# A change to a kernel

A Trainium2 kernel in raw Bass. Each change is traced through the code before it is run; then its result is given, and at the end why.

## The inputs

From the reference program:

~~~python
kernel_name = 'mk_adaln_d1_jaxref_r4_5ee368'
~~~

The reference program's inputs, by name, type and shape:

~~~text
L0_attn_x: float32 [4, 512, 512]
L0_attn_wq: float32 [512, 3072]
L0_attn_wkv_a: float32 [512, 192]
L0_attn_wkv_b: float32 [128, 4096]
L0_attn_wo: float32 [2048, 512]
L0_ffn_wa: float32 [512, 16]
L0_ffn_rg: float32 [16, 512, 256]
L0_ffn_rgb: float32 [16, 256]
L0_ffn_rw1: float32 [16, 512, 256]
L0_ffn_rb1: float32 [16, 256]
L0_ffn_rw2: float32 [16, 256, 512]
L0_ffn_rb2: float32 [16, 512]
L0_ffn_sg: float32 [2, 512, 256]
L0_ffn_sgb: float32 [2, 256]
L0_ffn_sw1: float32 [2, 512, 256]
L0_ffn_sb1: float32 [2, 256]
L0_ffn_sw2: float32 [2, 256, 512]
L0_ffn_sb2: float32 [2, 512]
L0_c: float32 [4, 512]
L0_wmod: float32 [512, 3072]
~~~

## The kernel

This version passes the check below. Parts that the changes do not touch are left out, as marked.

~~~python
from contextlib import ExitStack
import numpy as np
import concourse.bass as bass
from concourse import mybir
ALU = mybir.AluOpType
ACT = mybir.ActivationFunctionType
AX = mybir.AxisListType
F32 = mybir.dt.float32
F32R = mybir.dt.float32r
BF16 = mybir.dt.bfloat16
I32 = mybir.dt.int32
U32 = mybir.dt.uint32
B, S, D = 4, 512, 512
H, NOPE, ROPE, VD, LORA = 16, 128, 64, 128, 128
E, SH, F = 16, 2, 256
P = 128
DC = D // P
FC = F // P
TB = S // P
# ... lines 20 to 25 left out
TOP = 2
PB = P
NBLK = (B * S * TOP - E) // PB + E
# ... lines 29 to 33 left out
    def __init__(self, eng, sem, base=0):
        self.eng, self.sem, self.base, self.n = eng, sem, base, 0
# ... lines 36 to 41 left out
class Kernel:
    def __init__(self, nc, ctx, ins, out):
# ... lines 44 to 54 left out
        self.mhl_d = d("mhl_d", [H // 2, P, 2, 2, D], F32)
        self.w1s_d = d("w1s_d", [NE, P, DC, 2, 2 * F], F32)
        self.w2s_d = d("w2s_d", [NE, P, FC, 2, D], F32)
# ... lines 58 to 64 stand in the diff
    def ps(self, name, shape, dt, ctx):
        return ctx.enter_context(self.nc.psum_tensor(name, shape, dt))
    def sem(self, name):
        self.sems.append(self.nc.alloc_semaphore(name=name))
        return self.sems[-1]
# ... lines 70 to 81 left out
class Front:
    def __init__(self, K, ctx):
        sb = lambda n, s, d: K.sb(n, s, d, ctx)
# ... lines 85 to 94 left out
    def stats(self, nc, dve, b, x, seen):
# ... lines 96 to 101 left out
        dve.sem_inc(self.step_v, 1)
# ... lines 103 to 106 left out
        nc.vector.tensor_scalar(self.ve[:, :], self.mv[:, :, 1], EPS, None, ALU.add).then_inc(self.var_ok, 1)
    def norm(self, nc, dve, b, x):
        dve.wait_ge(self.rstd_ok, b + 1)
        for t in range(TB):
            m = nc.vector.tensor_scalar(x[:, t], x[:, t], self.mv[:, t, 0:1], self.rs[:, t:t + 1], ALU.subtract, ALU.mult)
# ... lines 112 to 115 left out
class Batch:
# ... lines 117 to 129 left out
        self.K = K
    def load_w(self, sp, g, u):
        sp.dma_start(self.wqk[:, u].rearrange("p s c n -> p (s c n)").bitcast(F32),
                     self.K.wqk_d[bass.ds(g % H, 1)].rearrange("a p s c n -> p (a s c n)")).then_inc(self.w_in[u], 16)
    def load_q(self, sp, g, u):
        sp.dma_start(self.qpe[:, u].bitcast(F32), self.K.qpe_d.rearrange("b g (h r) k n -> (b g h) (r k) n", r=HALF)[bass.ds(g, 1)]
                     .rearrange("a p n -> p (a n)")).then_inc(self.q_in[u], 16)
    def raw(self, sp, b, e, q, shared):
        g_, w_, d_ = ("sg", "sw1", "sw2") if shared else ("rg", "rw1", "rw2")
        one = bass.ds(e, 1)
# ... lines 140 to 154 left out
        sb = lambda n, s, d: K.sb(n, s, d, ctx)
# ... lines 156 to 167 left out
def stage_front(K, N, X, A, W, modcol):
# ... lines 169 to 181 left out
    with ExitStack() as ctx:
        sb = lambda n, s, d: K.sb(n, s, d, ctx)
# ... lines 184 to 191 left out
        hf = N.acc[:, 0:2]
        cf = N.acc[:, 2]
        kr = N.acc[:, 3]
        qc = N.t[:, :, :].rearrange("p (a b) n -> p a b n", a=2)
        qr = N.h[:, :, :].rearrange("p (a b) n -> p a b n", a=2)
        tab = N.rows
        cs, csg = N.t[0:B, 0], N.t[0:B, 1]
        maskf = N.acc[:, 3, 0:P]
# ... lines 200 to 225 left out
        def sync(sp):
# ... lines 227 to 287 left out
            sp.dma_start(N.rows[:, :, :], K.ins["c_rope"].rearrange("a p n -> p a n")).then_inc(t_in, 16)
# ... lines 289 to 332 left out
        def gpsimd(pool):
            def add(b, g):
                pool.wait_ge(q_rd, b * NG + g + 3)
                nc.gpsimd.tensor_tensor(qr[:, g % 2, 0], qc[:, 0, 0], qc[:, 1, 1], ALU.subtract)
                nc.gpsimd.tensor_tensor(qr[:, g % 2, 1], qc[:, 0, 1], qc[:, 1, 0], ALU.add).then_inc(rot, 1)
# ... lines 338 to 355 left out
        def scalar(act):
# ... lines 357 to 392 left out
            for u in range(2):
                act.sem_inc(out_h[u], 16)
                act.sem_inc(out_q[u], 16)
            act.sem_inc(out_k, KST)
            act.sem_inc(out_c, 16)
# ... lines 398 to 442 left out
        def vector(dve):
# ... lines 444 to 451 left out
            def h_whole_low(b, c):
                v = b % 2
                dve.wait_ge(h_hi, b * DC + c + 1)
                nc.vector.tensor_scalar(hf[:, c % 2], px[:, c % 2], mc[:, v, 1, c:c + 1], mc[:, v, 0, c:c + 1],
                                        ALU.mult, ALU.add).then_inc(h_full, 1)
# ... lines 457 to 464 left out
            def mod_row(v):
# ... lines 466 to 469 left out
                if v == 4:
                    nc.vector.tensor_scalar(m, pr, 1.0, None, ALU.add).then_inc(mod_ev, 1)
# ... lines 472 to 482 left out
                dve.sem_inc(mod_ok, 1)
# ... lines 484 to 486 left out
            def rope_key(b):
# ... lines 488 to 491 left out
                nc.vector.tensor_tensor(qc[0:ROPE, 1, 0], pc[ROPE:P, 1], tab[ROPE:P, 3], ALU.mult).then_inc(k_rd, 1)
                dve.wait_ge(k_rd, b + 2)
                nc.vector.tensor_tensor(kr, qc[:, 0, 0], qc[:, 1, 0], ALU.add).then_inc(k_rot, 1)
# ... lines 495 to 508 left out
            dve.sem_inc(q_rd, 2)
            for credit in (r_lo, k_rd, rot):
                dve.sem_inc(credit, 1)
            dve.wait_ge(silu, 1)
            nc.vector.tensor_tensor(csg, csg, cs, ALU.mult).then_inc(silu, 1)
# ... lines 514 to 528 left out
            nc.vector.tensor_scalar(W.mrow[:, 1], pm[0:B], 1.0, None, ALU.add).then_inc(row_ok, 1)
# ... lines 530 to 677 left out
class SecondNorm:
    def __init__(self, K, ctx):
        self.K = K
        sb = lambda n, s, d: K.sb(n, s, d, ctx)
        self.acc = sb("n_acc", [P, TB, D], F32)
        self.x = sb("n_x", [P, TB, D], F32)
        self.t = sb("n_t", [P, TB, D], F32)
        self.h_w = sb("n_h", [P, TB, RW], F32)
        self.rows_w = sb("n_rows", [P, 4, RW], F32)
        self.h, self.rows = self.h_w[:, :, 0:D], self.rows_w[:, :, 0:D]
# ... lines 688 to 697 left out
        self.h2_out, self.base_out, self.xs_zero = s("n_h2_out"), s("n_base_out"), s("n_xs_zero")
        self.named = s("n_named")
    def prepare(self, pool):
# ... lines 701 to 710 left out
        nc.gpsimd.memset(self.acc[:, :, :], 0.0).then_inc(self.acc_used, 1)
# ... lines 712 to 717 left out
        K = self.K
# ... lines 719 to 721 left out
    def steps(self, pool, b, n, base, freed=None, ready=None):
        K, nc, tt = self.K, self.K.nc, self.K.nc.gpsimd.tensor_tensor
# ... lines 724 to 726 left out
        def tiles(out, a, b_, op, sem):
            for i in range(0, TB, size):
                ins = tt(out[:, i:i + size], a[:, i:i + size], b_(i), op)
                if sem is ch.sem:
                    ins.then_inc(sem, 1)
                    ch.n += 1
            if sem is ch.sem:
# ... lines 734 to 738 left out
        tiles(t, self.acc, row(0), ALU.mult, ch.sem)
        if freed is None:
            nc.gpsimd.memset(self.acc[:, :, :], 0.0).then_inc(self.acc_used, 1)
        else:
            pool.sem_inc(freed, 1)
# ... lines 744 to 746 left out
        for i in range(TB):
            nc.gpsimd.tensor_scalar(self.h[:, i], self.x[:, i], self.mv[:, i, 0:1], self.rs[:, i:i + 1],
                                    ALU.subtract, ALU.mult).then_inc(ch.sem, 1)
            ch.n += 1
        pool.wait_ge(ch.sem, ch.base + ch.n)
        tiles(h, h, row(2), ALU.mult, ch.sem)
        tiles(h, h, row(1), ALU.add, ch.sem)
        if ready is None:
            pool.dma_start(K.h2_d[b * S:(b + 1) * S].rearrange("(t p) n -> p t n", p=P), h[:, :, :]).then_inc(self.h2_out, 16)
        else:
            pool.sem_inc(ready, 1)
        tiles(t, h, lambda i: self.b2[:, :].unsqueeze(1).broadcast_to([P, size, D]), ALU.add, ch.sem)
        tiles(x, x, row(3), ALU.mult, ch.sem)
        tiles(base, x, tile_of(t), ALU.add, ch.sem)
# ... lines 761 to 764 left out
    def stats(self, dve, n, fresh=True):
# ... lines 766 to 770 left out
        dve.sem_inc(self.step, 1)
# ... lines 772 to 774 left out
        nc.vector.tensor_scalar(self.ve[:, :], self.mv[:, :, 1], EPS, None, ALU.add).then_inc(self.var_ok, 1)
def stage_attention(K, N, X, A, front, rotated, mask_z):
# ... lines 777 to 784 left out
    with ExitStack() as ctx:
        sb = lambda n, s, d: K.sb(n, s, d, ctx)
# ... lines 787 to 797 left out
        acc = N.acc
# ... lines 799 to 861 left out
        with nc.Block() as block:
            @block.sync
            def _(sp):
# ... lines 865 to 867 left out
                def load_m(n, v):
                    sp.dma_start(mh[:, v].rearrange("p u s n -> p (u s n)").bitcast(F32),
                                 K.mhl_d[bass.ds(n % PAIRS, 1)].rearrange("a p u s n -> (a p) (u s n)")).then_inc(mh_in[v], 16)
                def keep(b, e, q):
                    one, o = bass.ds(e, 1), q % 2 * (D // 2)
# ... lines 873 to 926 left out
            def _(pool):
# ... lines 928 to 946 left out
                pool.sem_inc(landed_h, 1)
                pool.wait_ge(b_in[1], 32)
                pool.sem_inc(landed, 1)
                for r in range(0, NBLK, TB):
# ... lines 951 to 960 stand in the diff
                    if b + 1 < B:
                        pool.wait_ge(qp, H * b)
# ... lines 963 to 965 left out
                    pool.sem_inc(landed_c, 1)
                    if b + 1 < B:
                        pool.wait_ge(h_in[(b + 1) % 2], 16 * (b // 2 + 1))
                        pool.sem_inc(landed_h, 1)
                        pool.wait_ge(b_in[(b + 1) % 2], 32 * (b // 2 + 1))
                        pool.sem_inc(landed, 1)
# ... lines 972 to 980 left out
            def _(act):
# ... lines 982 to 993 left out
                def o_high(g, n, s, fresh):
                    act.wait_ge(pv, g + 1)
                    if not fresh:
                        act.wait_ge(ot, n * 4 - 3)
                    nc.scalar.activation(oT[:, s, 0], psY[:, :], ACT.Copy).then_inc(o_hi, 1)
                def p_high(g):
                    for k, (src, dst, _) in enumerate(groups):
                        act.wait_ge(pt, g * 3 + k + 1)
                        nc.scalar.activation(pT[:, 0, dst], src, ACT.Copy).then_inc(p_hi, 1)
# ... lines 1003 to 1025 left out
                for b in range(2):
                    act.sem_inc(ws_out[b], 32)
# ... lines 1028 to 1032 left out
            def _(dve):
                front_vector(dve)
                for landed_ in (landed_h, landed, landed_c):
                    dve.sem_inc(landed_, 1)
                for credit in (o_lo, p_lo):
                    dve.sem_inc(credit, 1)
                dve.sem_inc(ac, TB)
# ... lines 1040 to 1042 left out
                def softmax(g, between):
                    for i in range(TB):
                        dve.wait_ge(sc, g * 4 + max(i + 1, 2))
                        dve.sem_inc(step_d, 1)
                        w = (i + 1) * P
                        nc.vector.tensor_tensor_reduce(out=pr[i], in0=score[i][:, 0:w], in1=mask[:, S - w:S], scale=-1.0,
                                                       scalar=3e38, op0=ALU.add, op1=ALU.min,
# ... lines 1050 to 1053 left out
                def q_low(g):
                    dve.wait_ge(q_hi, g + 1)
                    nc.vector.scalar_tensor_tensor(out=qT[:, 1], in0=psX[:, :], scalar=SCALE, in1=qT[:, 0].bitcast(F32),
                                                   op0=ALU.mult, op1=ALU.subtract).then_inc(q_lo, 1)
# ... lines 1058 to 1060 left out
                def p_low(g):
                    for k, (src, dst, _) in enumerate(groups):
                        dve.wait_ge(p_hi, g * 3 + k + 1)
                        nc.vector.tensor_tensor(pT[:, 1, dst], src, pT[:, 0, dst].bitcast(F32), ALU.subtract).then_inc(p_lo, 1)
# ... lines 1065 to 1067 left out
                def add_out(n, t, src=psZ[:, :]):
# ... lines 1069 to 1072 left out
                    nc.vector.tensor_tensor(acc[:, t], src, acc[:, t], ALU.add).then_inc(ac, 1)
                def pair(n, v, early, last, phase, norm):
                    for u in range(2):
# ... lines 1076 to 1091 left out
                        if norm is not None:
# ... lines 1093 to 1101 left out
            def _(pe):
                def qproj(g, u, transposed):
# ... lines 1104 to 1106 left out
                    h_ = lambda c, s: hT[:, bass.ds((g // H) % 2, 1), c, s].rearrange("p a n -> p (a n)")
                    split3(nc, psX[:, :], [(wqk[:, u, 0, c], wqk[:, u, 1, c], h_(c, 0), h_(c, 1))
                                           for c in range(DC)]).then_inc(qp, 1)
                def scores(g, u):
# ... lines 1111 to 1113 left out
                    for i in range(TB):
# ... lines 1115 to 1117 left out
                        k_ = lambda src, s: src[:, bass.ds((g // H) % 2, 1), s, 0:w].rearrange("p a n -> p (a n)")
# ... lines 1119 to 1136 left out
                def transposes(g):
                    pe.wait_ge(nr, g * 4 + 4)
                    for k, (dst, _, parts) in enumerate(groups):
                        for j, o in parts:
                            for i in range(j, TB):
                                m = nc.tensor.transpose(dst[:, o + (i - j) * P:o + (i - j + 1) * P],
                                                        pr[i][:, j * P:(j + 1) * P], K.ident[:, :])
                        m.then_inc(pt, 1)
                def output(n, v, t, dst=psZ[:, :], ahead=0):
# ... lines 1146 to 1149 left out
                    split3(nc, dst, [(oT[:, v * 2 + u, 0, q], oT[:, v * 2 + u, 1, q], mh[:, v, u, 0], mh[:, v, u, 1])
# ... lines 1151 to 1170 left out
                pe.sem_inc(ot, 1)
# ... lines 1172 to 1177 left out
def stage_ffn(K, N):
    nc = K.nc
    NU = SH * FC
    LAST = B - 1
    RS = 3
    XS = 4
    NS = E + E * E + NBLK + P
    JL = NBLK // XS
    with ExitStack() as ctx:
        sb = lambda n, s, d, c=ctx: K.sb(n, s, d, c)
# ... lines 1188 to 1193 left out
        got = ring1[:, 0:RS].rearrange("p r c s n -> p (r c s) n").bitcast(F32)
        ys = sb("s_y", [P, 2, D], F32)
        with ExitStack() as own:
            lt = sb("s_lt", [2 * E, S], F32, own)
        oh = sb("s_oh", [P, XS, P], F32R)
        with ExitStack() as own:
            hx = sb("s_hx", [P, 2, TB, RW], F32, own)
        with ExitStack() as own:
            xT = sb("s_xT", [P, 2, 2, DC, PB], F32R, own)
            eT = sb("s_eT", [P, 2, 2, FC, PB], F32R, own)
            bs = sb("s_bs", [P, 2, 2 * F], F32R, own)
        at = sb("s_at", [P, 2 * TB, D], F32)
        sb("s_tail", [P, 2 * TB * EXT], F32)
        bst = lt[0:2 * SH, 0:F]
        bT = sb("s_bT", [P, FC, 2 * SH], F32)
        waf = sb("s_waf", [P, DC, E], F32)
# ... lines 1210 to 1216 stand in the diff
        sel = sb("s_sel", [P, NBLK], F32)
        row = sb("s_row", [P, 2], F32)
        tri, ones = sb("s_tri", [P, P], BF16), sb("s_ones", [P, P], BF16)
        mb = sb("s_mb", [P, NT, E], BF16)
        m1, m2, mt = sb("s_m1", [P, NT], F32), sb("s_m2", [P, NT], F32), sb("s_mt", [P, NT], F32)
        cnti = sb("s_cnti", [P, 2, E], I32)
        nb, first, base = sb("s_nb", [P, E], F32), sb("s_first", [P, E], F32), sb("s_base", [P, E], F32)
        bef = sb("s_bef", [P, 2, NBLK], F32)
        bt = N.acc
        small = N.rows[:, 0, 0:NS]
        trif = N.rows[:, 1, 0:P]
        braw = N.rows[0:48, 2:4]
        xg = N.rows_w
        free = N.t[:, :, :].rearrange("p t n -> p (t n)")
        wide = lambda n: free[:, n * NT * E:(n + 1) * NT * E].rearrange("p (t e) -> p t e", e=E)
# ... lines 1232 to 1238 stand in the diff
        blk = small[:, E + E * E:E + E * E + NBLK]
# ... lines 1240 to 1246 stand in the diff
        px = K.ps("s_px", [P, S], F32, ctx)
        pl = K.ps("s_pl", [P, S], F32, ctx)
        pr, pn = pl[:, 0:NT * E], pl[:, NT * E:NT * E + E]
        py = pl[:, 0:FC * PB]
        pgf = pg[:, :, :, :].rearrange("p a b n -> p (a b) n")
        sem = lambda n: K.sem("s_" + n)
        many = lambda n, c: [K.sem(f"s_{n}{i}") for i in range(c)]
        hx_in, sw1_in, sw2_in, wa_in = many("hx_in", 2), many("sw1_in", SH), many("sw2_in", SH), sem("wa_in")
        bt_in, bt_out, c_in, br_in = sem("bt_in"), sem("bt_out"), sem("c_in"), sem("br_in")
# ... lines 1256 to 1260 left out
        sh_o, base_ok = sem("sh_o"), sem("base_ok")
        dch, sig, mb_ok, ranks, zero = sem("dch"), sem("sig"), sem("mb_ok"), sem("ranks"), sem("zero")
        pos_ok, tab_ok = sem("pos_ok"), sem("tab_ok")
        xs_out = many("xs_out", B)
        pre1_in, pre2_in, rw1_in, rw2_in = many("pre1_in", RS), many("pre2_in", RS), many("rw1_in", RS), many("rw2_in", RS)
        landed1, landed2 = sem("landed1"), sem("landed2")
        x_in, tr, x_hi, x_lo = many("x_in", XS), sem("tr"), sem("x_hi"), sem("x_lo")
# ... lines 1268 to 1277 stand in the diff
        def blocks(eng, step):
            for u in range(XS):
                step(0, u)
            with eng.Fori(1, JL - 1) as j:
                for u in range(XS):
                    step(j, u)
            for j in (JL - 1, JL):
                for u in range(XS):
                    if j * XS + u < NBLK:
                        step(j, u)
        def left(j, u, n):
# ... lines 1289 to 1296 stand in the diff
                def rows(b, s):
                    sp.dma_start(hx[:, s, :, 0:D], K.h2_d[b * S:(b + 1) * S].rearrange("(t p) n -> p t n", p=P)).then_inc(hx_in[s], 16)
                def weights(dst1, dst2, e, s1, s2):
                    if dst1 is not None:
                        sp.dma_start(dst1.rearrange("p c s n -> p (c s n)").bitcast(F32),
                                     K.w1s_d[e].rearrange("p c s n -> p (c s n)")).then_inc(s1, 16)
                    if dst2 is not None:
                        sp.dma_start(dst2.rearrange("p f s n -> p (f s n)").bitcast(F32),
                                     K.w2s_d[e].rearrange("p f s n -> p (f s n)")).then_inc(s2, 16)
                def sums(b):
# ... lines 1307 to 1313 stand in the diff
                sp.dma_start(bst[SH:2 * SH], K.ins["L0_ffn_sb1"]).then_inc(wa_in, 16)
                weights(w1[:, 0], None, E, sw1_in[0], None)
                rows(1, 1)
                sp.wait_ge(x_t, DC)
                rows(2, 0)
                weights(w1[:, 1], None, E + 1, sw1_in[1], None)
                for e in range(SH):
                    weights(None, w2[:, e], E + e, None, sw2_in[e])
                sp.wait_ge(acc_free, 1)
                sums(0)
# ... lines 1324 to 1330 stand in the diff
                for p in (0, 32):
                    for n, (name, o) in enumerate((("rgb", 0), ("rb1", F))):
# ... lines 1333 to 1335 left out
                sp.wait_ge(bt_out, 16)
                sums(1)
# ... lines 1338 to 1340 left out
                rows(0, 0)
                keep(1)
                sp.wait_ge(bt_out, 32)
                sums(2)
# ... lines 1345 to 1347 left out
                for b in range(B):
                    sp.dma_start(gb4[:, b], K.mod_d[b:b + 1, 0:D].broadcast_to([P, D])).then_inc(g4_in, 16)
# ... lines 1350 to 1353 left out
                sp.sem_inc(landed1, 1)
                sp.wait_ge(pre2_in[0], 16)
                sp.sem_inc(landed2, 1)
                keep(2)
                for e in range(1, RS):
                    sp.wait_ge(pre1_in[e], 16)
                    sp.sem_inc(landed1, 1)
                    sp.wait_ge(pre2_in[e], 16)
                    sp.sem_inc(landed2, 1)
                sp.wait_ge(tab_ok, 1)
                sp.sem_inc(step_p, 1)
                def expert(e, i, s):
                    sp.wait_ge(oo, sp.value_load(lead[0:1, bass.ds(e - 2, 1)], min_val=1, max_val=NBLK))
                    sp.sem_inc(step_p, 1)
                    sp.dma_start(ring1[:, s].rearrange("p c s n -> p (c s n)").bitcast(F32),
                                 K.w1s_d[bass.ds(e, 1)].rearrange("a p c s n -> (a p) (c s n)")).then_inc(rw1_in[s], 16)
                    sp.dma_start(ring2[:, s].rearrange("p f s n -> p (f s n)").bitcast(F32),
                                 K.w2s_d[bass.ds(e, 1)].rearrange("a p f s n -> (a p) (f s n)")).then_inc(rw2_in[s], 16)
                    sp.wait_ge(rw1_in[s], i * 16)
                    sp.sem_inc(landed1, 1)
                    sp.wait_ge(rw2_in[s], i * 16)
                    sp.sem_inc(landed2, 1)
                with sp.Fori(1, E // RS) as i:
                    for s in range(RS):
# ... lines 1378 to 1388 stand in the diff
                sp.wait_ge(o_out, 16 * NT)
            @block.gpsimd
            def _(pool):
# ... lines 1392 to 1394 left out
                pool.sem_inc(base3, 1)
                def spread(b, src):
                    for t in range(TB):
                        for k in range(TOP):
                            n = b * TB + t
                            pool.indirect_dma_start(out=K.xs_d, out_offset=bass.IndirectOffsetOnAxis(ap=pos[:, k, n:n + 1], axis=0),
                                                    in_=src[:, t], in_offset=None).then_inc(xs_out[b], 16)
# ... lines 1402 to 1410 left out
                for b in range(B):
                    pool.wait_ge(xs_out[b], 16 * TB * TOP)
# ... lines 1413 to 1421 stand in the diff
                load_x(2, 2)
                load_x(3, 3)
                pool.wait_ge(last_out, 16)
                pool.wait_ge(bt_out, 16 * LAST)
                def step(j, u):
                    k = j * XS + u
                    if left(j, u, XS):
                        pool.wait_ge(meta_ok, k + 1)
                        pool.sem_inc(step_q, 1)
# ... lines 1431 to 1443 stand in the diff
                def h_high(b, c):
                    act.wait_ge(x_t, turn(c, b) + 1)
                    nc.scalar.activation(hT[:, b, c, 0], spot(c, b), ACT.Copy).then_inc(h_hi, 1)
                def logits(b):
                    act.wait_ge(lg, b + 1)
                    src = px if b == LAST else po[:, 0]
# ... lines 1450 to 1493 left out
                def one_hot(k, u):
                    nc.scalar.activation(oh[:, u], sel[:, bass.ds(k, 1)].broadcast_to([P, P]), ACT.Copy).then_inc(oh_ok, 1)
# ... lines 1496 to 1507 left out
                def step(j, u):
                    k = j * XS + u
                    if left(j, u, 1):
                        if past(j, u, 1):
                            act.wait_ge(fo, k)
                        x_high(k + 1, u + 1)
                    if past(j, u, 2):
                        act.wait_ge(oo, k - 1)
                    if left(j, u, 2):
                        one_hot(k + 2, (u + 2) % XS)
# ... lines 1518 to 1520 left out
                    if not past(j, u, 1):
# ... lines 1522 to 1524 left out
                act.wait_ge(oo, NBLK)
# ... lines 1526 to 1529 left out
            def _(dve):
                over = lambda a: a.unsqueeze(2).broadcast_to([P, NT, E])
                under = lambda a: a.unsqueeze(1).broadcast_to([P, NT, E])
                tt_, v = nc.vector.tensor_tensor, nc.vector
                ch = Chain(dve, dch)
                def h_low(b, c):
                    dve.wait_ge(h_hi, turn(c, b) + 1)
                    tt_(hT[:, b, c, 1], spot(c, b), hT[:, b, c, 0].bitcast(F32), ALU.subtract).then_inc(h_lo, 1)
                def times(b, m):
# ... lines 1539 to 1541 left out
                    v.scalar_tensor_tensor(out=ys[:, m % 2], in0=pg[:, m % 2, 1], scalar=bT[:, m % FC, SH + m // FC:SH + m // FC + 1],
                                           in1=ys[:, m % 2], op0=ALU.add, op1=ALU.mult).then_inc(y_ok, 1)
                def y_low(b, m):
                    dve.wait_ge(y_hi, b * NU + m + 1)
                    tt_(yT[:, m, 1], ys[:, m % 2], yT[:, m, 0].bitcast(F32), ALU.subtract).then_inc(y_lo, 1)
                def update(b, t):
                    n = b * TB + t
                    dst = bt[:, t] if b < LAST else N.x[:, t]
                    if t == 0:
# ... lines 1551 to 1557 stand in the diff
                    if hot is oh1:
                        dve.wait_ge(c_in, 48)
                        dve.wait_ge(sig, 1)
                        ch.after(v.tensor_copy(tri[:, :], trif))
                    ch.after(v.tensor_reduce(m[:, :], af, AX.X, ALU.max))
                    ch.after(tt_(t1, af, over(m[:, :]), ALU.is_equal))
                    ch.after(tt_(t1, t1, under(rev), ALU.mult))
                    ch.after(v.tensor_reduce(mt[:, :], t1, AX.X, ALU.max))
                    ch.after(tt_(hot, t1, over(mt[:, :]), ALU.is_equal))
                    ch.after(v.tensor_scalar(ext[:, :, 1 if hot is oh1 else 2], mt[:, :], -1.0, float(E), ALU.mult, ALU.add))
                    if hot is oh1:
                        flat = lambda a: a.rearrange("p t e -> p (t e)")
                        ch.after(v.scalar_tensor_tensor(out=flat(af), in0=flat(hot), scalar=-2.0, in1=flat(af),
                                                        op0=ALU.mult, op1=ALU.add))
                    else:
                        tt_(mb[:, :, :], oh1, oh2, ALU.add).then_inc(mb_ok, 1)
                def bases():
                    dve.wait_ge(ranks, 1)
                    ch.after(v.tensor_scalar(cnti[:, 0], pn, 1.0, float(PB - 1), ALU.max, ALU.add))
                    ch.after(v.tensor_scalar(cnti[:, 1], cnti[:, 0], PB.bit_length() - 1, None, ALU.logical_shift_right))
                    ch.after(v.tensor_copy(nb[:, :], cnti[:, 1]))
                    ch.after(tt_(tt, before, nb[:, :].unsqueeze(1).broadcast_to([P, E, E]), ALU.mult))
                    ch.after(v.tensor_reduce(first[:, :], tt, AX.X, ALU.add))
                    ch.after(v.tensor_scalar(base[:, :], first[:, :], float(PB), None, ALU.mult))
                    ch.after(tt_(rank, pr.rearrange("p (t e) -> p t e", e=E), under(base[:, :]), ALU.add))
                def places():
                    for k, hot in enumerate((oh1, oh2)):
                        ch.after(tt_(t1, rank, hot, ALU.mult))
                        ch.after(v.tensor_reduce(mt[:, :], t1, AX.X, ALU.add))
                        ch.after(v.tensor_copy(pos[:, k], mt[:, :]))
                    for b, dst in ((2, hx[:, 0]), (1, hx[:, 1]), (LAST, N.h_w)):
                        label(b, dst)
                    dve.sem_inc(pos_ok, 1)
                def label(b, dst):
                    ch.after(v.tensor_copy(dst[:, :, D:RW], ext[:, b * TB:(b + 1) * TB]))
                def shares():
                    ch.after(tt_(mt[:, :], m1[:, :], m2[:, :], ALU.add))
                    ch.after(v.reciprocal(mt[:, :], mt[:, :]))
                    ch.after(tt_(ext[:, :, 3], m1[:, :], mt[:, :], ALU.mult))
                    ch.after(tt_(ext[:, :, 4], m2[:, :], mt[:, :], ALU.mult))
                    ch.after(v.tensor_scalar(ext[:, :, 0], count[:, 0:NT], float(P), row[:, 0:1], ALU.mult, ALU.add))
                def spans():
                    ch.after(v.tensor_copy(lead[:, :], first[:, :]))
                    ch.after(tt_(first[:, :], first[:, :], nb[:, :], ALU.add))
                    ch.after(tt_(cmp, first[:, :].unsqueeze(1).broadcast_to([P, NBLK, E]),
                                 blk.unsqueeze(2).broadcast_to([P, NBLK, E]), ALU.is_le))
                def tables():
                    ch.after(v.tensor_reduce(bef[:, 0], cmp, AX.X, ALU.add))
                    ch.after(v.tensor_reduce(bef[:, 1], cmp[:, :, RS - 1::RS], AX.X, ALU.add))
                    ch.after(v.tensor_scalar(bef[:, 0], bef[:, 0], float(E - 1), None, ALU.min))
                    ch.after(v.tensor_scalar(be1[:, :], bef[:, 0], 1.0, None, ALU.add))
                    ch.after(v.scalar_tensor_tensor(out=slot[:, :], in0=bef[:, 1], scalar=-float(RS), in1=bef[:, 0],
                                                    op0=ALU.mult, op1=ALU.add))
                    ch.after(v.tensor_scalar(row[:, 1:2], row[:, 0:1], -32.0, None, ALU.add))
# ... lines 1612 to 1614 left out
                    dve.sem_inc(tab_ok, 1)
                v.memset(wa[:, :, 2 * E:P].bitcast(U32), 0).then_inc(wa_zero, 1)
                tt_(two[:, :], K.ident[0:2 * E, 0:E], K.ident[0:2 * E, E:2 * E], ALU.add)
# ... lines 1618 to 1620 left out
                tt_(wa[:, :, E:2 * E], waf[:, :, :], wa[:, :, 0:E].bitcast(F32), ALU.subtract).then_inc(wa_ok, 1)
                dve.wait_ge(bias_t, 1)
                v.tensor_copy(bT[:, :, :], po[:, 0, 0:FC * 2 * SH].rearrange("p (f a) -> p f a", f=FC)).then_inc(bias_ok, 1)
# ... lines 1624 to 1647 left out
                for m in range(NU):
# ... lines 1649 to 1655 left out
                    elif m == 3:
# ... lines 1657 to 1659 left out
                        dve.sem_inc(ext_ok, 1)
# ... lines 1661 to 1668 left out
                def x_low(k, u):
                    dve.wait_ge(x_hi, k + 1)
                    tt_(xT[:, u % 2, 1], px[:, :].rearrange("p (c n) -> p c n", c=DC), xT[:, u % 2, 0].bitcast(F32),
                        ALU.subtract).then_inc(x_lo, 1)
# ... lines 1673 to 1689 stand in the diff
                        dve.wait_ge(bs_hi, 1)
                        tt_(bs[32:32 + E], braw[32:32 + E],
                            eT[32:32 + E].rearrange("p u s f n -> p u (s f n)").bitcast(F32), ALU.subtract).then_inc(bs_ok, 1)
# ... lines 1693 to 1695 left out
                def step(j, u):
                    k = j * XS + u
                    if left(j, u, 1):
                        x_low(k + 1, u + 1)
# ... lines 1700 to 1732 stand in the diff
                    n = turn(c, b)
                    if n >= 6:
                        pe.wait_ge(h_lo, n - 1)
# ... lines 1736 to 1739 left out
                def router(b):
# ... lines 1741 to 1743 left out
                    dst = px[:, :] if b == LAST else po[:, 0]
                    for c in range(DC):
                        for s_ in range(2):
                            m = nc.tensor.matmul(dst, wa[:, c], hT[:, b, c, s_], start=c + s_ == 0, stop=c + s_ == DC)
# ... lines 1748 to 1754 left out
                def first_(b, m, a, done):
# ... lines 1756 to 1764 left out
                    split3(nc, pg[:, m % 2, a], [(w1[:, e, c, 0, o], w1[:, e, c, 1, o], hT[:, b, c, 0], hT[:, b, c, 1])
                                                 for c in range(DC)]).then_inc(done, 1)
                def second(b, t):
                    i = b * TB + t
                    if i >= 2:
                        pe.wait_ge(base_ok, i - 1)
# ... lines 1771 to 1775 left out
                    split3(nc, po[:, t % 2], [(yT[:, m, 0, q], yT[:, m, 1, q], w2[:, m // FC, m % FC, 0], w2[:, m // FC, m % FC, 1])
                                              for m in range(NU)]).then_inc(sh_o, 1)
                def part(b, t, ms):
                    for m in ms:
                        q = slice(t * P, (t + 1) * P)
                        o, y, w = po[:, t % 2], yT[:, m, :, q], w2[:, m // FC, m % FC]
# ... lines 1782 to 1785 left out
                def first_two(b):
                    if b == LAST:
                        pe.wait_ge(yo_ok, NBLK)
                    for t in range(2):
                        pe.wait_ge(base_ok, b * TB + t - 1)
# ... lines 1791 to 1810 left out
                for f in range(FC):
                    m = nc.tensor.transpose(po[:, 0, f * 2 * SH:(f + 1) * 2 * SH], bst[:, f * P:(f + 1) * P],
# ... lines 1813 to 1856 left out
                def trans(k, j, u):
                    pe.wait_ge(x_in[u % XS], j * 16 + 16)
                    if past(j, u % XS, 1):
                        pe.wait_ge(x_lo, k)
                    for c in range(DC):
                        m = nc.tensor.transpose(px[:, c * P:(c + 1) * P], xg[:, u % XS, c * P:(c + 1) * P], K.ident[:, :])
                    m.then_inc(tr, 1)
                def expert(k):
                    return pe.value_load(be1[0:1, bass.ds(k, 1)], min_val=1, max_val=E)
                def place(k):
                    return pe.value_load(slot[0:1, bass.ds(k, 1)], min_val=0, max_val=RS - 1)
                def gated(k, u, e, s):
# ... lines 1869 to 1871 left out
                    w = lambda c, i: ring1[:, bass.ds(s, 1), c, i].rearrange("p a n -> p (a n)")
                    for c in range(DC):
# ... lines 1874 to 1876 left out
                        if c == 1 and k + 1 < NBLK:
                            ahead = expert(k + 1)
                        elif c == 2 and k + 1 < NBLK:
                            ahead = (ahead, place(k + 1))
# ... lines 1881 to 1883 left out
                def out(k, u, e, s):
                    pe.wait_ge(landed2, e)
                    pe.wait_ge(e_lo, k + 1)
                    w = lambda f, i: ring2[:, bass.ds(s, 1), f, i].rearrange("p a n -> p (a n)")
                    for f in range(FC):
                        nc.tensor.matmul(po[:, u % 2], eT[:, u % 2, 0, f], w(f, 0), start=f == 0, stop=False)
                        nc.tensor.matmul(po[:, u % 2], eT[:, u % 2, 0, f], w(f, 1), start=False, stop=False)
                        nc.tensor.matmul(po[:, u % 2], eT[:, u % 2, 1, f], w(f, 0), start=False, stop=False)
                    nc.tensor.matmul(po[:, u % 2], oh[:, u], bs[:, 1], start=False, stop=True).then_inc(oo, 1)
                def step(k, e, s, old):
# ... lines 1894 to 1897 left out
                    if k >= 3:
                        pe.wait_ge(yo_ok, k - 2)
# ... lines 1900 to 1914 left out
                pe.wait_ge(base_ok, LAST * TB)
                pe.sem_inc(step_e, 1)
# ... lines 1917 to 1920 left out
                pe.wait_ge(yo_ok, NBLK - 2)
# ... lines 1922 to 1928 left out
def program(nc, ins, out):
    with ExitStack() as ctx:
        K = Kernel(nc, ctx, ins, out)
        K_N = ExitStack()
        with K_N:
            N = SecondNorm(K, K_N)
# ... lines 1935 to 1972 left out
~~~

## The check

Each version is built for the chip and then run in the instruction-level simulator with its race detector on. The run must end, and the outputs must be finite and agree with the reference within bounds. A version can fail by a data race, a semaphore race, a deadlock, NaN or inf, wrong values, a read of memory that it has not written, or a refusal by the build. The simulator fills memory that was never written with NaN and refuses most reads of bytes that still belong to an earlier tile. The race detector takes semaphore waits and drains, with what follows from them, as order. Queue order serves between TensorE's matmuls and transposes, except in the row-tile case below; on another engine it does not order a compute instruction's write after an earlier compute instruction's read, whatever the distance. It also counts as data races, when nothing orders them, two engines on one PSUM bank and 32-partition quadrant, reads included; two matmuls from different row tiles of one tiling mode into one bank and quadrant; and two Pool instructions in which different Q7 cores both read or both write the same 16 partitions, the cores being counted from each operand's start partition. A wait on an engine's compute instruction covers its earlier compute instructions. Most reads of SBUF or PSUM bytes last written under another tensor's name are refused, padding included.

## Change 1, to the kernel above

~~~diff
--- before.py
+++ after.py
@@ -58,7 +58,7 @@
         self.base_d = d("base_d", [B, TB, P, D], F32)
         self.h2_d = d("h2_d", [B * S, D], F32)
         self.xs_d = d("xs_d", [NBLK * PB, RW], F32)
-        self.acc_d = d("acc_d", [B * S + NBLK * PB, D], F32)
+        self.acc_d = [d(f"acc{n}_d", [B * S + NBLK * PB, D], F32) for n in range(2)]
         self.ident = self.sb("ident", [P, P], F32)
     def sb(self, name, shape, dt, ctx=None):
         return (ctx or self.ctx).enter_context(self.nc.sbuf_tensor(name, shape, dt))
@@ -951,10 +951,12 @@
                     n = min(TB, NBLK - r)
                     pool.wait_ge(pv, 4 + r // TB)
                     if r:
-                        pool.wait_ge(N.xs_zero, 16 * (r // TB))
+                        pool.wait_ge(N.xs_zero, 16 * (r // TB + min(r // TB, B)))
                         N.chain.after(nc.gpsimd.tensor_scalar(N.h_w[:, :, D:D + 1], N.h_w[:, :, D:D + 1], float(TB * P), None, ALU.add))
                     pool.dma_start(K.xs_d[r * P:(r + n) * P].rearrange("(t p) n -> p t n", p=P), N.h_w[:, 0:n]).then_inc(N.xs_zero, 16)
-                pool.wait_ge(N.xs_zero, 16 * (-(-NBLK // TB)))
+                    if r // TB < B:
+                        pool.dma_start(K.acc_d[1][r * P:(r + TB) * P].rearrange("(t p) n -> p t n", p=P), N.h[:, :, :]).then_inc(N.xs_zero, 16)
+                pool.wait_ge(N.xs_zero, 16 * (-(-NBLK // TB) + B))
                 for b in range(1, B):
                     pool.wait_ge(pv, H * b)
                     load_c(b)
@@ -1210,7 +1212,7 @@
         wa = sb("s_wa", [P, DC, P], F32R)
         two = sb("s_two", [2 * E, E], F32)
         ext = sb("s_ext", [P, NT, EXT], F32)
-        own, dest = sb("s_own", [P, XS, 4], F32), sb("s_dest", [P, XS], I32)
+        own, dest = sb("s_own", [P, XS, 5], F32), sb("s_dest", [P, XS], I32)
         pos = sb("s_pos", [P, TOP, NT], I32)
         be1, slot = sb("s_be1", [P, NBLK], I32), sb("s_slot", [P, NBLK], I32)
         lead = sb("s_lead", [P, E], I32)
@@ -1232,7 +1234,7 @@
         af, oh1, oh2, t1, rank = (wide(n) for n in range(5))
         tt = free[:, 5 * NT * E:5 * NT * E + E * E].rearrange("p (e f) -> p e f", f=E)
         cmp = free[:, 0:NBLK * E].rearrange("p (k e) -> p k e", e=E)
-        yo = N.t[:, 0:2]
+        yo = N.acc
         y2 = N.t[:, 3].rearrange("p (u f) -> p u f", u=2)
         rev = small[:, 0:E]
         before = small[:, E:E + E * E].rearrange("p (e f) -> p e f", f=E)
@@ -1240,7 +1242,7 @@
         count = small[:, NS - P:NS]
         mine = bef[:, 0]
         gb4 = N.h
-        turns = [*range(10), 12, 10, 11, 13, 14, 15]
+        turns = [*range(9), 12, 9, 13, 10, 14, 11, 15]
         done = lambda t: at[:, t] if t < 2 * TB else (N.acc if t < LAST * TB else N.x)[:, t % TB]
         pg = K.ps("s_pg", [P, 2, 2, S], F32, ctx)
         po = K.ps("s_po", [P, 2, D], F32, ctx)
@@ -1268,10 +1270,10 @@
         bs_zero, bs_hi, bs_ok, oh_ok = sem("bs_zero"), sem("bs_hi"), sem("bs_ok"), sem("oh_ok")
         fo, eg, em, et, e_hi, e_lo = sem("fo"), sem("eg"), sem("em"), sem("et"), sem("e_hi"), sem("e_lo")
         step_e, step_p, step_q = sem("step_e"), sem("step_p"), sem("step_q")
-        oo, yo_ok, y_out = sem("oo"), sem("yo_ok"), many("y_out", 2)
+        oo, yo_ok, y_out = sem("oo"), sem("yo_ok"), many("y_out", XS)
         a_in, g4_in = many("a_in", B), sem("g4_in")
         ext_ok, meta_ok, mch, last_out = sem("ext_ok"), sem("meta_ok"), sem("mch"), sem("last_out")
-        o_ok, o_out = sem("o_ok"), sem("o_out")
+        o_ok, o_out, cch, placed = sem("o_ok"), sem("o_out"), sem("cch"), sem("placed")
         N.sems("s_")
         turn = lambda c, b: b * DC + c
         spot = lambda c, b: po[:, 1] if b and c % 2 else (px[:, :] if b else pgf[:, c])
@@ -1289,8 +1291,7 @@
             return not isinstance(j, int) or j * XS + u + n < NBLK
         def past(j, u, n):
             return not isinstance(j, int) or j * XS + u >= n
-        tiles_m = [[], [0, 1, 2], [3, 4, 5], [6, 7]]
-        tiles_t = [[8, 9], [10, 11], [], []]
+        tiles_m = [[], [0, 1], [2, 3, 4], [5, 6, 7]]
         with nc.Block() as block:
             @block.sync
             def _(sp):
@@ -1307,7 +1308,7 @@
                     sp.dma_start(bt[:, :, :], K.base_d[b].rearrange("t p n -> p t n")).then_inc(bt_in, 16)
                 def keep(b):
                     sp.wait_ge(base_ok, b * TB + TB)
-                    sp.dma_start(K.acc_d[b * S:(b + 1) * S].rearrange("(t p) n -> p t n", p=P), bt[:, :, :]).then_inc(bt_out, 16)
+                    sp.dma_start(K.acc_d[0][b * S:(b + 1) * S].rearrange("(t p) n -> p t n", p=P), bt[:, :, :]).then_inc(bt_out, 16)
                 rows(0, 0)
                 sp.dma_start(waf[:, :, :], K.ins["L0_ffn_wa"].rearrange("(c p) e -> p c e", p=P)).then_inc(wa_in, 16)
                 sp.dma_start(bst[0:SH], K.ins["L0_ffn_sgb"]).then_inc(wa_in, 16)
@@ -1324,7 +1325,7 @@
                 sp.wait_ge(up, NU)
                 weights(ring1[:, 0], ring2[:, 0], 0, pre1_in[0], pre2_in[0])
                 sp.wait_ge(base3, 1)
-                sp.dma_start(K.acc_d[LAST * S:B * S].rearrange("(t p) n -> p t n", p=P), N.x[:, :, :]).then_inc(last_out, 16)
+                sp.dma_start(K.acc_d[0][LAST * S:B * S].rearrange("(t p) n -> p t n", p=P), N.x[:, :, :]).then_inc(last_out, 16)
                 sp.dma_start(small, K.ins["c_small"].broadcast_to([P, NS])).then_inc(c_in, 16)
                 sp.dma_start(row[:, 0:1], K.ins["c_row"]).then_inc(c_in, 16)
                 sp.dma_start(trif, K.ins["c_const"][2]).then_inc(c_in, 16)
@@ -1378,11 +1379,12 @@
                         expert(i * RS + s, i, s)
                 for e in range(E // RS * RS, E):
                     expert(e, e // RS, e % RS)
-                for v in range(2):
-                    sp.wait_ge(y_out[v], 16 * ((NBLK - v + 1) // 2))
-                for b in range(B):
-                    sp.dma_start(got[:, b * TB:(b + 1) * TB] if b < LAST else N.x[:, :, :], K.acc_d[b * S:(b + 1) * S].rearrange("(t p) n -> p t n", p=P)
-                                 ).then_inc(a_in[b], 16)
+                for n in (1, 0):
+                    for u in (n, n + 2):
+                        sp.wait_ge(y_out[u], 16 * ((NBLK - u + 3) // 4))
+                    for b in (0, 1, LAST, 2):
+                        dst = got[:, (n * LAST + b) * TB:(n * LAST + b + 1) * TB] if b < LAST else (N.x, N.rows)[n][:, :, :]
+                        sp.dma_start(dst, K.acc_d[n][b * S:(b + 1) * S].rearrange("(t p) n -> p t n", p=P)).then_inc(a_in[b], 16)
                 for i, t in enumerate(turns):
                     sp.wait_ge(o_ok, i + 1)
                     sp.dma_start(K.out[t // TB, (t % TB) * P:(t % TB + 1) * P, :], done(t)).then_inc(o_out, 16)
@@ -1413,9 +1415,9 @@
                 pool.wait_ge(tab_ok, 1)
                 def load_x(k, u):
                     pool.dma_start(xg[:, u], K.xs_d[bass.ds(k * PB, PB), :]).then_inc(x_in[u], 16)
-                def place(v, u):
-                    pool.indirect_dma_start(out=K.acc_d, out_offset=bass.IndirectOffsetOnAxis(ap=dest[:, u:u + 1], axis=0),
-                                            in_=yo[:, v], in_offset=None, compute_op=ALU.add).then_inc(y_out[v], 16)
+                def place(n, u):
+                    pool.indirect_dma_start(out=K.acc_d[n], out_offset=bass.IndirectOffsetOnAxis(ap=dest[:, u:u + 1], axis=0),
+                                            in_=yo[:, u], in_offset=None, compute_op=ALU.add).then_inc(y_out[u], 16)
                 load_x(0, 0)
                 load_x(1, 1)
                 pool.wait_ge(bs_ok, 1)
@@ -1431,13 +1433,14 @@
                         load_x(k + XS, u)
                     if past(j, u, 1):
                         pool.wait_ge(yo_ok, k)
-                        if past(j, u, 2):
-                            pool.wait_ge(y_out[u % 2], 16 * (j * 2 + u // 2))
+                        if past(j, u, 3):
+                            pool.wait_ge(y_out[(u + 1) % XS], j * 16 + (16 if u == 3 else 0))
+                        pool.sem_inc(placed, 1)
                         pool.sem_inc(step_q, 1)
                         place((u + 1) % 2, (u + 3) % XS)
                 blocks(pool, step)
                 pool.wait_ge(yo_ok, NBLK)
-                pool.wait_ge(y_out[NBLK % 2], 16 * (NBLK // 2))
+                pool.wait_ge(y_out[(NBLK - 3) % XS], 16 * ((NBLK - 3) // XS + 1))
                 place((NBLK - 1) % 2, (NBLK - 1) % XS)
             @block.scalar
             def _(act):
@@ -1551,7 +1554,7 @@
                         if b < LAST:
                             dve.wait_ge(bt_in, 16 * b + 16)
                         else:
-                            dve.wait_ge(a_in[LAST], 16)
+                            dve.wait_ge(a_in[LAST], 32)
                     dve.wait_ge(sh_o, n + 1)
                     tt_(dst, po[:, t % 2], dst, ALU.add).then_inc(base_ok, 1)
                 def best(m, hot):
@@ -1673,17 +1676,18 @@
                 def meta(k, u):
                     info = lambda i, n: xg[:, u, D + i:D + i + n]
                     tt_(own[:, u, 0:2], info(1, 2), mine[:, bass.ds(k, 1)].broadcast_to([P, 2]), ALU.is_equal).then_inc(mch, 1)
-                    v.tensor_copy(dest[:, u:u + 1], info(0, 1))
+                    v.tensor_copy(own[:, u, 4:5], info(0, 1))
                     dve.wait_ge(mch, k * 2 + 1)
                     tt_(own[:, u, 2:4], own[:, u, 0:2], info(3, 2), ALU.mult).then_inc(mch, 1)
                     dve.wait_ge(mch, k * 2 + 2)
                     tt_(own[:, u, 2:3], own[:, u, 2:3], own[:, u, 3:4], ALU.add).then_inc(meta_ok, 1)
-                def rows(k, j, u, fresh):
+                def rows(k, u, n):
                     dve.wait_ge(oo, k + 1)
                     dve.wait_ge(meta_ok, k + 1)
-                    if not fresh:
-                        dve.wait_ge(y_out[u % 2], j)
-                    v.tensor_scalar(yo[:, u % 2], po[:, u % 2], own[:, u % XS, 2:3], None, ALU.mult).then_inc(yo_ok, 1)
+                    if n is not None:
+                        dve.wait_ge(placed, n)
+                    v.tensor_copy(dest[:, u:u + 1], own[:, u, 4:5])
+                    v.tensor_scalar(yo[:, u], po[:, (u + 2) % 2], own[:, u, 2:3], None, ALU.mult).then_inc(yo_ok, 1)
                 for t in range(TB):
                     update(2, t)
                     if t == 0:
@@ -1700,33 +1704,46 @@
                     dve.wait_ge(eg, k + 1)
                     tt_(y2[:, u % 2], pg[:, u % 2, 0, F:2 * F], y2[:, u % 2], ALU.mult).then_inc(em, 1)
                     if past(j, u, 1):
-                        rows(k - 1, (j * 2 + (u - 1) // 2) * 16, (u + 3) % XS, not past(j, u, 3))
+                        rows(k - 1, (u + 3) % XS, j * XS + u - 2 if past(j, u, XS) else None)
                     dve.wait_ge(e_hi, k + 1)
                     tt_(eT[:, u % 2, 1], py.rearrange("p (f n) -> p f n", f=FC), eT[:, u % 2, 0].bitcast(F32),
                         ALU.subtract).then_inc(e_lo, 1)
                     if left(j, u, 1):
                         meta(k + 1, (u + 1) % XS)
+                dve.wait_ge(bt_out, 16 * LAST)
                 blocks(dve, step)
-                rows(NBLK - 1, (NBLK - 1) // 2 * 16, (NBLK - 1) % XS, False)
-                def scaled(ts):
+                rows(NBLK - 1, (NBLK - 1) % XS, NBLK - 2)
+                done_n = [0]
+                def sums(ts):
                     for t in ts:
-                        if t % TB == 0 and t < LAST * TB:
-                            dve.wait_ge(a_in[t // TB], 16)
-                        if t >= LAST * TB:
-                            dve.wait_ge(base_ok, t + 1)
-                        tt_(done(t), done(t) if t >= LAST * TB else got[:, t], gb4[:, t // TB], ALU.mult).then_inc(o_ok, 1)
+                        dve.wait_ge(a_in[t // TB], 32)
+                        tt_(done(t), got[:, t], got[:, LAST * TB + t], ALU.add).then_inc(cch, 1)
+                    for t in ts:
+                        done_n[0] += 1
+                        dve.wait_ge(cch, done_n[0])
+                        tt_(done(t), done(t), gb4[:, t // TB], ALU.mult).then_inc(o_ok, 1)
+                def final(t):
+                    dve.wait_ge(base_ok, LAST * TB + t + 1)
+                    tt_(N.x[:, t], N.x[:, t], gb4[:, LAST], ALU.mult).then_inc(o_ok, 1)
                 dve.wait_ge(g4_in, 16 * B)
                 for m in range(NU):
                     times(LAST, m)
                     y_low(LAST, m)
-                    scaled(tiles_m[m])
+                    sums(tiles_m[m])
+                dve.wait_ge(a_in[LAST], 32)
                 for t in range(TB):
+                    tt_(N.x[:, t], N.x[:, t], N.rows[:, t], ALU.add).then_inc(cch, 1)
+                done_n[0] += TB
+                for t in range(TB):
+                    if t == 0:
+                        dve.wait_ge(cch, done_n[0])
                     update(LAST, t)
-                    if t < 2:
-                        if t:
-                            scaled([12])
-                        scaled(tiles_t[t])
-                scaled([13, 14, 15])
+                    if t == 0:
+                        sums([8])
+                    else:
+                        final(t - 1)
+                        sums([8 + t])
+                final(TB - 1)
             @block.tensor
             def _(pe):
                 def x_trans(b, c):
~~~

### Trace

1. The diff, hunk by hunk.
- `acc_d` becomes two DRAM tensors.
- The attention Pool loop also DMAs `N.h` into `acc_d[1]` for four trips. The `xs_zero` counts change.
- `own` grows from 4 to 5 columns.
- `yo` moves from `N.t[:, 0:2]` to all four tiles of `N.acc`.
- `turns` is reordered.
- `y_out` has 4 semaphores. `cch` and `placed` are new. `tiles_m` changes and `tiles_t` goes.
- `keep` and the `last_out` DMA write `acc_d[0]`.
- The sync tail gathers both accumulators into `got`, `N.x` and `N.rows`.
- `place` selects an accumulator and slot, with new waits and `sem_inc(placed, 1)`.
- `update(LAST, 0)` waits for 32. `meta` and `rows` stage `dest` through `own` column 4.
- DVE waits `bt_out` before the blocks. The final sums are rewritten.

2. Constants: NBLK = 4080//128 + 16 = 47, XS = 4, JL = 11, NU = 4, B*S = 2048. Blocks run 0 to 46, the last in slot 2.

3. Zeroing: trips i = 0..11. After trip 0 the count is 32, and trip 1 waits 16*(1+1) = 32. Trip 5 waits 16*(5+4) = 144, which is 5 xs DMAs plus 4 acc DMAs. The final wait is 16*(12+4) = 256. Rows written in `acc_d[1]` are 0..2047, exactly those gathered later. The only write in between is to column D of `h_w`, outside `N.h`. The initial fill of `h_w` is in omitted lines. The same bytes already serve as the x part of padding rows under the name `xs_zero`, so nothing printed speaks against zeros. Rows 2048 and up of `acc_d[1]` are unwritten, like the old tensor's, whose every use is in the diff. They are never gathered.

4. Pool at step k = 4j+u places block k-1: accumulator (u+1)%2 = (k-1)%2, slot (u+3)%4 = (k-1)%4. The Trainium skill's DMA page says an accumulating DMA must wait for the earlier one's semaphore on the same bytes. Is block k-3, of the same parity, waited for? Slot (k-3)%4 is (u+1)%4. At k=3 (j=0,u=3) the wait is `y_out[0]` ≥ 16, block 0. At k=4 it is `y_out[1]` ≥ 16, block 1. At k=22 (j=5,u=2), `y_out[3]` ≥ 80: blocks 3,7,11,15,19, five DMAs. At k=46, `y_out[3]` ≥ 176: blocks 3..43, eleven. The tail waits `y_out[0]` ≥ 192, blocks 0..44, then places 46 into `acc_d[0]`. Each semaphore has only one DMA in flight. Initial writes to `acc_d[0]` are ordered by `last_out` and `bt_out`, those to `acc_d[1]` by the Pool wait of 256.

5. Does `placed` protect the ring? `placed` = m follows completion of block m-3. `rows(k-1)` rewrites the slot of block k-5 and waits for k-2, which gives block k-5. At k=4 it waits 2 for a slot without an earlier block. At k=5 it waits 3, and block 0 is done. The tail `rows(46, 2, 45)` needs block 42, and 45-3 = 42. Pool reaches 46 increments. Pool step k-2 needs only `yo_ok` k-2 and `meta_ok` k-1, both produced before DVE's wait in step k, so no cycle arises.

6. `dest` is now written after the `placed` wait and before the `yo_ok` instruction, so Pool's `yo_ok` wait covers it. `own` column 4 is written before `meta_ok`, which `rows` waits on. The fp32 to int32 copy in SBUF is the cast `dest` received before.

7. May `meta(k+1)` overwrite `own` while `rows(k-3)` still reads it? From k=4, the wait `placed` ≥ k-2 follows Pool's `yo_ok` ≥ k-2, which is `rows(k-3)`. At k=3 there is no placed wait. However `rows(2)` waits `oo` 3, and PE has `if k >= 3: pe.wait_ge(yo_ok, k - 2)` in its step 3. With the tail's `pe.wait_ge(yo_ok, NBLK - 2)` guarding block 46, that pacing belongs to out(k-1), since block k-1 reuses the po bank of block k-3. Thus `oo` 3 follows `yo_ok` 1, and the overwrite is ordered. The full body of the PE step is omitted.

8. `yo` on `N.acc`: `bt` is the same memory, read by `keep(2)`. `dve.wait_ge(bt_out, 16 * LAST)` = 48 closes this. `keep(2)` needs `base_ok` 12, already issued by DVE's `update(2, t)`, and its printed predecessors on sync are weight loads, so no printed dependence on a block exists. The bank read, `(u + 2) % 2`, equals u%2, the bank PE writes.

9. Sync counts: u=1 gives 49//4 = 12, u=3 gives 47//4 = 11, u=0 gives 50//4 = 12, u=2 gives 48//4 = 12. The block counts per slot are 12, 12, 12, 11 for slots 0..3.

10. The gather for n=1 starts when block 46 may still be running. It writes `got` 12..23, half of ring1 slot 1 and all of slot 2. Can gated(46) still read them? Block 45 is placed after `yo_ok` 46, issued in DVE step 46 after `dve.wait_ge(eg, k + 1)` = 47. That follows the whole pg result of block 46, so its ring1 reads are over. Block 46's remaining output uses ring2. Expert loads into ring1 were waited on by sync. `got` has 3*4*2 = 24 tiles, and the largest end is (3+2+1)*4 = 24.

11. `N.rows` is xg memory. trans(46) precedes gated(46), so its reads are over; `meta(46)` ran in DVE step 45. `N.x` is filled after all `y_out` totals, and Pool had `last_out` first.

12. `a_in` gets 32 per batch, and every use waits 32, after every block. Hence `at`, which reuses xT/eT/bs space, is written after their readers finish. Tiles 8..11 go to `N.acc`, whose scatter reads are complete.

13. `cch`: sums give 2+3+3 = 8, then four adds give 12 and the wait is 12. `sums([8])` waits 13, and later ones 14, 15, 16. `final(t)` waits `base_ok` 13+t, issued by its update. The `o_ok` order is 0..8, 12, 9, 13, 10, 14, 11, 15, identical to `turns`. `tiles_m` has four entries for NU = 4.

14. Space grows by 16 bytes per partition before rounding. Semaphores grow by four; the total cannot be formed from the printed lines.

15. Weighing: no printed line fails. The riskiest access is the early gather into ring1 and `N.rows` while block 46 is unfinished, closed by `dve.wait_ge(eg, k + 1)` before `rows(k - 1, ...)`. The forecast is a pass, with residual doubt over the omitted fill of `N.h` and the semaphore total.

Verdict before the run: it passes the check (chance of passing: 84 in 100).

### Result

The version passed the check. It also gave the right result on a Trainium2 chip.

## Why change 1 passed

A near version failed with a data race:

~~~text
RaceCondition: Single-core race (core 0)
WRITE(n_t) without proper synchronization with prior op READ(n_t) which is PE instruction #6788, but this WRITE is only synchronized with PE instructions through #6787. The current op is SDMA packets on HWDGE queue of SP (qSPDynamicHW) engines 0,1,2,3,4,5,6,7,8,9,10,11,12,13,14,15 (#730 on engine 0).
Prior Instruction I-17217 :  PE Matmult wait:S[s_em]>=47 out=[dt.float32@s_pl_set:[[512, 128], [1, 128]]] in=[dt.float32@ident_set:[[128, 128], [1, 128]], dt.float32@n_t_set+1536:[[2048, 128], [1, 128]]] start_tensor_calc=True stop_tensor_calc=True is_transpose=True tile_size=(128, 128) tile_position=(0, 0) 
[cut]
~~~

From that version to this one:

~~~diff
--- before.py
+++ after.py
@@ -1384,5 +1384,5 @@
                         sp.wait_ge(y_out[u], 16 * ((NBLK - u + 3) // 4))
                     for b in (0, 1, LAST, 2):
-                        dst = got[:, (n * LAST + b) * TB:(n * LAST + b + 1) * TB] if b < LAST else (N.x, N.t)[n][:, :, :]
+                        dst = got[:, (n * LAST + b) * TB:(n * LAST + b + 1) * TB] if b < LAST else (N.x, N.rows)[n][:, :, :]
                         sp.dma_start(dst, K.acc_d[n][b * S:(b + 1) * S].rearrange("(t p) n -> p t n", p=P)).then_inc(a_in[b], 16)
                 for i, t in enumerate(turns):
@@ -1733,5 +1733,5 @@
                 dve.wait_ge(a_in[LAST], 32)
                 for t in range(TB):
-                    tt_(N.x[:, t], N.x[:, t], N.t[:, t], ALU.add).then_inc(cch, 1)
+                    tt_(N.x[:, t], N.x[:, t], N.rows[:, t], ALU.add).then_inc(cch, 1)
                 done_n[0] += TB
                 for t in range(TB):
~~~

The early gather is the tightest place. Sync takes the `n = 1` results after `y_out[1]` and `y_out[3]` only, so block 46 may still be in the PE.

Block 45 is placed after Pool's `yo_ok` 46. DVE issues that in its step 46, after `dve.wait_ge(eg, k + 1)` = 47. This orders PE work through gated(46); `rows(45)` also waits `oo` 46, the end of out(45). Neither covers block 46's transposes of `y2`, which is `N.t[:, 3]`.

The near version sent the LAST gather into `N.t`. Its message names that pair: the SP write to `n_t` against a PE transpose reading `n_t_set+1536` with `wait:S[s_em]>=47`. Element 1536 is 3 × 512, tile 3. Order reached only PE #6787, and the read is #6788. Whether #6787 is the last gated matmul of block 46 or the last matmul of out(45) cannot be told, as the PE step body is left out.

This version writes `(N.x, N.rows)[n]`. `N.rows` is the `xg` memory. Its last PE reads, in trans(46), likely precede gated(46), as the PE step body is left out. Those lie behind the same wait. The DVE reads of `xg` in meta(46) are in step 45 and take only columns from D on, outside `N.rows`. The ring1 half of the gather depends on the same order.

The deciding rule is the check's: semaphore waits, with what they cover, count as order. The cause comes from the code and the message.

The trace in hindsight. The forecast was right. Steps 10 and 11 decided it: `eg` 47 ends the ring1 reads, and `N.rows` has no reader left. The near message supports that boundary.

Step 5: "needs only `yo_ok` k-2 and `meta_ok` k-1" is false; Pool step k-2 also waits `y_out` for block k-5. That DMA is already issued, so still no cycle.

Step 8: "its printed predecessors on sync are weight loads" is false; `gb4` loads, `sums` and `bt_out` waits stand there too. None needs a block.

Step 3 (fill of `N.h`), steps 7 and 11 (PE step order) and step 14 (semaphore total) rested on left-out lines. The pass settles the fill and the build's limits for this run.

To carry over. When a gather is started before the last block ends, list every later reader of its destination in that block and check that the wait chain reaches past the last one; a wait that covers the first matmuls does not cover transposes issued after them.
